# A change to a kernel

A Trainium2 kernel in raw Bass. Each change is traced through the code before it is run; then its result is given, and at the end why.

## The inputs

From the reference program:

~~~python
kernel_name = 'mk_gnn_preln_d1_gnn_r8_a946c1'
~~~

The reference program's inputs, by name, type and shape:

~~~text
x: float32 [12500, 256]
src: int32 [212500]
dst: int32 [212500]
L0_gnn_g0: float32 [256]
L0_gnn_b0: float32 [256]
L0_gnn_W1a: float32 [256, 256]
L0_gnn_b1a: float32 [256]
L0_gnn_g1: float32 [256]
L0_gnn_bt1: float32 [256]
L0_gnn_W1b: float32 [256, 256]
L0_gnn_b1b: float32 [256]
L0_gnn_W2a: float32 [256, 256]
L0_gnn_b2a: float32 [256]
L0_gnn_g2: float32 [256]
L0_gnn_bt2: float32 [256]
L0_gnn_W2b: float32 [256, 256]
L0_gnn_b2b: float32 [256]
~~~

## The kernel

This version passes the check below. Lines that stand in the diff are not repeated here, as marked.

~~~python
from contextlib import ExitStack
import concourse.bass as bass
from concourse import mybir
P = 128
N = 12500
D = 256
E = 212500
KC = D // P
LN_EPS = 1e-5
BN_EPS = 1e-5
NB = (N + P - 1) // P
NPAD = NB * P
# ... lines 13 to 18 stand in the diff
TAIL = E - (NG - 1) * GE
NS = NG + NB - 1
R = 4
RW = 272
NC_G = (NG + P - 1) // P
F32 = mybir.dt.float32
I32 = mybir.dt.int32
ALU = mybir.AluOpType
ACT = mybir.ActivationFunctionType
def build(nc, x, src, dst, g0, b0, W1a, b1a, g1, bt1, W1b, b1b, W2a, b2a, g2, bt2, W2b, b2b, out):
    tables = [nc.dram_tensor(f"node_rows_{i}", (NPAD, D), F32, kind="Internal").ap() for i in range(2)]
    layers = [(W1a, b1a, g1, bt1, W1b, b1b), (W2a, b2a, g2, bt2, W2b, b2b)]
    ctx = ExitStack()
    with ctx:
        def sb(name, shape, dt=F32):
            return ctx.enter_context(nc.sbuf_tensor(name, shape, dt))
        def pb(name, shape):
# ... lines 36 to 45 stand in the diff
        onehot = sb("onehot", [P, 2, G, P])
        iota_row = sb("iota_row", [P, P])
        part_col = sb("part_col", [P, 1])
        ident = sb("ident", [P, P])
        ones = sb("ones", [P, P])
        block_start = sb("block_start", [P, NB])
        block_starts_next = sb("block_starts_next", [P, NB - 1])
        walk_iota = sb("walk_iota", [P, NS])
        group_no = sb("group_no", [P, NC_G])
        group_dst_i = sb("group_dst_i", [P, NC_G], I32)
        group_dst = sb("group_dst", [P, NC_G])
        passed = sb("passed", [P, NB - 1])
        first_block = sb("first_block", [P, NC_G])
# ... lines 59 to 78 stand in the diff
        bn_shift = sb("bn_shift", [P, KC])
        bn_var = sb("bn_var", [P, KC])
        bn_root = sb("bn_root", [P, KC])
# ... lines 82 to 88 stand in the diff
        agg_ps = [pb(f"agg_ps{i}", [P, 512]) for i in range(2)]
# ... lines 90 to 96 stand in the diff
        setup_done = sem("setup_done")
        setup_products = sem("setup_products")
        walk_ready = sem("walk_ready")
        ln_step = sem("ln_step")
        waits_passed = sem("waits_passed")
        newton_step = sem("newton_step")
        ln_measured = sem("ln_measured")
        ln_scaled = sem("ln_scaled")
        ln_rooted = sem("ln_rooted")
        bn_rooted = sem("bn_rooted")
# ... lines 107 to 123 stand in the diff
        bn_step = sem("bn_step")
        bn_inverted = sem("bn_inverted")
        bn_fold = sem("bn_fold")
        act_ready = sem("act_ready")
        y_done = sem("y_done")
        y_biased = sem("y_biased")
        y_out = sem("y_out")
# ... lines 131 to 141 stand in the diff
            first = (NCH - 1) * CH * P
            cut = first + (CH - 1) * P
            return ((dram[first:cut, :].rearrange("(k p) f -> p k f", p=P), sbuf[:, 0:CH - 1, :]),
                    (dram[cut:N, :], sbuf[0:LAST, CH - 1, :]))
        def x_slot(i):
# ... lines 147 to 175 stand in the diff
                sp.dma_start(group_dst_i[0:n, c:c + 1], firsts.rearrange("(p j) -> p j", j=1),
                             allow_slow_non_contiguous=True).then_inc(edges_loaded, 16)
            for i, (wa, _, _, _, wb, bb) in enumerate(layers):
                sp.dma_start(w_a[i][:, :, :], wa.rearrange("(k p) f -> p k f", p=P)).then_inc(consts_loaded, 16)
                sp.dma_start(w_b[i][:, :, :], wb.rearrange("(k p) f -> p k f", p=P)).then_inc(consts_loaded, 16)
                sp.dma_start(bias_b[i][:, :], bb.partition_broadcast(P)).then_inc(consts_loaded, 16)
# ... lines 182 to 223 stand in the diff
            load_again(1, 1)
            with sp.Fori(0, NCH // 2 - 2) as i:
                for j in range(2):
                    sp.wait_ge(y_out, i * (2 * CH) + (NB + (j + 1) * CH))
                    sp.dma_start(dram_chunk(out, i * 2 + j), chunk_of(i * 2 + j)).then_inc(out_stored, 16)
                    load_again(i * 2 + (j + 2), j)
            for c in range(NCH - 4, NCH):
                sp.wait_ge(y_out, NB + (c + 1) * CH)
                if c < NCH - 1:
                    sp.dma_start(dram_chunk(out, c), chunk_of(c)).then_inc(out_stored, 16)
                if c == NCH - 4:
                    load_again(NCH - 2, 0)
                if c == NCH - 3:
                    for dram, sbuf in short_chunk(x, x_slot(1)):
                        sp.dma_start(sbuf, dram).then_inc(x_again[1], 16)
            for dram, sbuf in short_chunk(out, chunk_of(NCH - 1)):
                sp.dma_start(dram, sbuf).then_inc(out_stored, 16)
# ... lines 241 to 249 stand in the diff
            pool.iota(block_start[:, :], [[P, NB]], base=0, channel_multiplier=0, allow_small_or_imprecise_dtypes=True)
            pool.iota(group_no[:, :], [[P, NC_G]], base=0, channel_multiplier=1, allow_small_or_imprecise_dtypes=True)
            pool.iota(walk_iota[:, :], [[1, NS]], base=0, channel_multiplier=0, allow_small_or_imprecise_dtypes=True)
            pool.memset(ones[:, :], 1.0)
            pool.memset(degree[:, :], 1.0)
# ... lines 255 to 276 stand in the diff
            mm.then_inc(setup_products, 1)
            pe.wait_ge(setup_done, 7 + 2 * NC_G)
            for c in range(NC_G):
                mm = pe.matmul(set_ps[0:1, c * P:(c + 1) * P], group_step[:, c:c + 1], ident[:, :],
                               start=(c == 0), stop=(c == NC_G - 1), skip_group_check=True)
            mm.then_inc(setup_products, 1)
            def transpose_block(n, par):
                pe.wait_ge(node_major_ready, n + 1)
                pe.wait_ge(transpose_read, n + 1)
                for k in range(KC):
                    mm = pe.transpose(tr_ps[par][:, k * P:(k + 1) * P], node_major[:, par, k * P:(k + 1) * P], ident[:, :])
                mm.then_inc(transposed, 1)
            with pe.Fori(0, NB // 2) as i:
                for j in range(2):
                    transpose_block(i * 2 + j, j)
            pe.wait_ge(bn_step, BN + 1)
            for v in range(2):
                for k in range(KC):
                    mm = pe.matmul(set_ps[:, (v * KC + k) * P:(v * KC + k + 1) * P], ones[:, :], diag[:, v, k, :],
                                   start=(v + k == 0), stop=(v + k == KC), skip_group_check=True)
# ... lines 297 to 305 stand in the diff
                    for t in range(G):
                        mm = pe.matmul(agg_ps[par][:, 0:width], onehot[:, par, t, :],
# ... lines 308 to 336 stand in the diff
                        m = i * 2 + (layer * NB + j)
                        pe.wait_ge(act_ready, m + 1)
                        pe.wait_ge(y_biased, m + 1)
                        for k in range(KC):
                            mm = pe.matmul(mm_ps[j][:, 0:D], feat_major[:, j, k, :], w_b[layer][:, k, :],
                                           start=(k == 0), stop=(k == KC - 1))
                        mm.then_inc(y_done, 1)
# ... lines 344 to 385 stand in the diff
                    copy_block(i * 2 + j, i * 2 + j, j)
            act.wait_ge(consts_loaded, 16 * CONST_DMAS)
# ... lines 388 to 423 stand in the diff
                        for k in range(KC):
# ... lines 425 to 437 stand in the diff
            dve.sem_inc(sums_added, 2)
            dve.sem_inc(transpose_read, 2)
            dve.sem_inc(y_biased, 2)
            def inverse_root(r, half, var, root, before, done):
                dve.reciprocal(r, root).then_inc(newton_step, 1)
                dve.wait_ge(newton_step, before + 1)
                dve.scalar_tensor_tensor(half, var, -0.5, r, ALU.mult, ALU.mult).then_inc(newton_step, 1)
                dve.wait_ge(newton_step, before + 2)
# ... lines 446 to 484 stand in the diff
            setup(dve.tensor_scalar(block_starts_next[:, :], block_start[:, 0:NB - 1], float(P), None, ALU.add))
            setup(dve.tensor_copy(group_dst[:, :], group_dst_i[:, :]))
            for c in range(NC_G):
                dve.wait_ge(setup_done, done)
                setup(dve.tensor_scalar(passed[:, :], block_starts_next[:, :], group_dst[:, c:c + 1], 0.0,
                                        ALU.is_le, ALU.add, accum_out=first_block[:, c:c + 1]))
            dve.wait_ge(setup_done, done)
            setup(dve.scalar_tensor_tensor(group_step[:, :], group_no[:, :], 0.0, first_block[:, :], ALU.is_gt, ALU.mult))
            dve.wait_ge(setup_done, done)
            setup(dve.tensor_tensor(group_step[:, :], group_step[:, :], group_no[:, :], ALU.add))
            dve.wait_ge(setup_done, done)
            for c in range(NC_G):
                setup(dve.tensor_scalar(reached[:, c, :], walk_iota[:, :], group_step[:, c:c + 1], None, ALU.is_ge))
            dve.wait_ge(setup_products, 1)
            setup(dve.tensor_scalar(step_group[:, :], set_ps[0:1, 0:NS], -1.0, None, ALU.add))
# ... lines 500 to 509 stand in the diff
                measure(lambda k: tr_ps[par][:, k * P:(k + 1) * P], b, width).then_inc(transpose_read, 1)
            with dve.Fori(0, NB // 2 - 1) as i:
                for j in range(2):
                    measure_h(i * 2 + j, j, P)
            measure_h(NB - 2, 0, P)
# ... lines 515 to 521 stand in the diff
                dve.tensor_scalar(bn_var[:, :], bn_mv[:, :, 1], BN_EPS, None, ALU.add).then_inc(bn_step, 1)
                dve.wait_ge(bn_rooted, which + 1)
                inverse_root(bn_rstd[:, :], bn_half[:, :], bn_var[:, :], bn_root[:, :], 3 * (NCH + which), bn_inverted)
                dve.wait_ge(bn_inverted, which + 1)
                dve.tensor_tensor(bn_scale[:, :], bn_rstd[:, :], gamma, ALU.mult).then_inc(bn_step, 1)
                dve.wait_ge(bn_step, base + 3)
                dve.scalar_tensor_tensor(bn_shift[:, :], bn_mv[:, :, 0], -1.0, bn_scale[:, :], ALU.mult, ALU.mult
                                         ).then_inc(bn_fold, 1)
                dve.wait_ge(bn_fold, which + 1)
                dve.tensor_tensor(bn_shift[:, :], bn_shift[:, :], beta, ALU.add).then_inc(bn_step, 1)
                dve.wait_ge(bn_step, base + 4)
            dve.wait_ge(consts_loaded, 16 * CONST_DMAS)
            dve.wait_ge(transpose_read, NB + 2)
            scale_and_shift(0, vec[:, 0, :], vec[:, 1, :])
            for v, column in enumerate((bn_scale, bn_shift)):
                for k in range(KC):
                    ins = dve.tensor_scalar(diag[:, v, k, :], ident[:, :], column[:, k:k + 1], None, ALU.mult)
            ins.then_inc(bn_step, 1)
            dve.wait_ge(setup_products, 3)
            dve.tensor_copy(affine_rows[:, :, :].rearrange("p v f -> p (v f)"), set_ps[:, :]).then_inc(setup_done, 1)
            done += 1
# ... lines 543 to 549 stand in the diff
                        block_start[:, bass.ds(b, 1)],
# ... lines 551 to 596 stand in the diff
                        par, b = u % 2, i * (2 * CH) + u
                        if layer == 1 and u == 0:
                            dve.wait_ge(x_again[0], i * 16 + 16)
                        if layer == 1 and u == CH:
                            dve.wait_ge(x_again[1], x_odd)
                        dve.wait_ge(y_done, b + (first + 3))
                        dve.tensor_tensor(pre_relu[:, par, :], mm_ps[par][:, 0:D], bias_b[layer][:, :], ALU.add
                                          ).then_inc(y_biased, 1)
                        dve.wait_ge(y_biased, b + (first + 3))
                        if layer == 0:
                            dve.tensor_scalar(block_of(b), pre_relu[:, par, :], 0.0, None, ALU.max).then_inc(y_out, 1)
                        else:
                            dve.scalar_tensor_tensor(block_of(b), pre_relu[:, par, :], 0.0, x_slot(u // CH)[:, u % CH, :],
                                                     ALU.max, ALU.add).then_inc(y_out, 1)
                with dve.Fori(0, NCH // 2 - 1) as i:
                    finish(i, i * 16 + 16)
                finish(NCH // 2 - 1, (NCH // 2 + 1) * 16)
            for layer in range(2):
                walk(layer)
                dense(layer)
_INS = ["x", "src", "dst"] + [f"L0_gnn_{n}" for n in
                              ("g0", "b0", "W1a", "b1a", "g1", "bt1", "W1b", "b1b", "W2a", "b2a", "g2", "bt2", "W2b", "b2b")]
def kernel(**inputs):
    import numpy as np
    import concourse.bacc as bacc
    from concourse.bass_utils import run_bass_kernel_spmd
    nc = bacc.Bacc("TRN2", target_bir_lowering=False, num_devices=1)
    arrays, aps = {}, []
    for name in _INS:
        a = np.ascontiguousarray(inputs[name])
        arrays[f"in_{name}"] = a
        aps.append(nc.dram_tensor(f"in_{name}", a.shape, mybir.dt.from_np(a.dtype), kind="ExternalInput").ap())
    out = nc.dram_tensor("out_0", (N, D), F32, kind="ExternalOutput").ap()
    build(nc, *aps, out)
    r = run_bass_kernel_spmd(nc, [arrays], core_ids=[0])
    return r.results[0]["out_0"]
~~~

## The check

Each version is built for the chip and then run in the instruction-level simulator with its race detector on. The run must end, and the outputs must be finite and agree with the reference within bounds. A version can fail by a data race, a semaphore race, a deadlock, NaN or inf, wrong values, a read of memory that it has not written, or a refusal by the build. The simulator fills memory that was never written with NaN and refuses most reads of bytes that still belong to an earlier tile.

## Change 1, to the kernel above

~~~diff
--- before.py
+++ after.py
@@ -13,6 +13,7 @@
 LAST = N - (NB - 1) * P
 CH = 7
 NCH = NB // CH
+LB = NCH // 2
 G = 8
 GE = G * P
 NG = (E + GE - 1) // GE
@@ -36,10 +37,9 @@
             return ctx.enter_context(nc.psum_tensor(name, shape, F32))
         def sem(name):
             return ctx.enter_context(nc.semaphore(name))
-        acc = sb("acc", [P, NB * D])
+        acc = sb("acc", [P, (NB + 1) * D])
         degree = sb("degree", [P, NB])
         rows = sb("rows", [P, R * G * RW])
-        src_all = sb("src_all", [P, NG * G], I32)
         dst_int = sb("dst_int", [P, NG * G], I32)
         dst_all = sb("dst_all", [P, NG * G])
         src_stage = sb("src_stage", [P, R * G], I32)
@@ -59,20 +59,22 @@
         group_step = sb("group_step", [P, NC_G])
         reached = sb("reached", [P, NC_G, NS])
         step_group = sb("step_group", [1, NS], I32)
+        step_block = sb("step_block", [1, NS], I32)
         step_slot = sb("step_slot", [1, NS], I32)
+        step_ends = sb("step_ends", [1, NS], I32)
         group_first_step = sb("group_first_step", [1, NC_G * P], I32)
         w_a = [sb(f"w_a{i}", [P, KC, D]) for i in range(2)]
         w_b = [sb(f"w_b{i}", [P, KC, D]) for i in range(2)]
         vec = sb("vec", [P, 8, KC])
         bias_b = [sb(f"bias_b{i}", [P, D]) for i in range(2)]
         ln_stats = sb("ln_stats", [P, CH, 6])
-        ln_mv = sb("ln_mv", [P, 2, CH, 2])
-        ln_var = sb("ln_var", [P, 2, CH])
-        ln_root = sb("ln_root", [P, 2, CH])
+        ln_mv = sb("ln_mv", [P, LB, CH, 2])
+        ln_var = sb("ln_var", [P, LB, CH])
+        ln_root = sb("ln_root", [P, LB, CH])
         ln_half = sb("ln_half", [P, CH])
-        ln_scale = sb("ln_scale", [P, 2, CH])
-        ln_bias = sb("ln_bias", [P, 2, CH])
-        bn_stats = sb("bn_stats", [P, KC, NB * 6])
+        ln_scale = sb("ln_scale", [P, LB, CH])
+        ln_bias = sb("ln_bias", [P, LB, CH])
+        bn_stats = sb("bn_stats", [P, KC, (NB + 1) * 6])
         bn_mv = sb("bn_mv", [P, KC, 2])
         bn_rstd = sb("bn_rstd", [P, KC])
         bn_scale = sb("bn_scale", [P, KC])
@@ -82,7 +84,7 @@
         bn_half = sb("bn_half", [P, KC])
         diag = sb("diag", [P, 2, KC, P])
         affine_rows = sb("affine_rows", [P, 2, D])
-        scaled = sb("scaled", [P, 2, D])
+        scaled = sb("scaled", [P, D])
         node_major = sb("node_major", [P, 2, D])
         feat_major = sb("feat_major", [P, 2, KC, P])
         pre_relu = sb("pre_relu", [P, 2, D])
@@ -90,7 +92,7 @@
         tr_ps = [pb(f"tr_ps{i}", [P, 512]) for i in range(2)]
         mm_ps = [pb(f"mm_ps{i}", [P, 512]) for i in range(2)]
         set_ps = pb("set_ps", [P, 512])
-        x_loaded = [sem(f"x_loaded{i}") for i in range(2)]
+        x_loaded = [sem(f"x_loaded{i}") for i in range(LB)]
         edges_loaded = sem("edges_loaded")
         consts_loaded = sem("consts_loaded")
         pool_consts = sem("pool_consts")
@@ -107,17 +109,19 @@
         ln_ready = sem("ln_ready")
         h_ready = sem("h_ready")
         table_stored = sem("table_stored")
-        src_staged = sem("src_staged")
+        src_staged = [sem(f"src_staged{i}") for i in range(R)]
         slot_landed = [sem(f"slot_landed{i}") for i in range(R)]
         groups_ready = sem("groups_ready")
-        groups_free = sem("groups_free")
         onehot_ready = sem("onehot_ready")
         steps_done = sem("steps_done")
         sums_added = sem("sums_added")
         node_major_ready = sem("node_major_ready")
         transposed = sem("transposed")
         transpose_read = sem("transpose_read")
-        scaled_ready = sem("scaled_ready")
+        sum_scaled = sem("sum_scaled")
+        sum_ready = sem("sum_ready")
+        sum_transposed = sem("sum_transposed")
+        sum_taken = sem("sum_taken")
         z_done = sem("z_done")
         z_kept = sem("z_kept")
         z_measured = sem("z_measured")
@@ -131,11 +135,11 @@
         x_again = [sem(f"x_again{i}") for i in range(2)]
         out_stored = sem("out_stored")
         def block_of(b):
-            return acc[:, bass.ds(b * D, D)]
+            return acc[:, bass.ds(b * D + D, D)]
         def half_block(b, k):
-            return acc[:, bass.ds(b * D + k * P, P)]
+            return acc[:, bass.ds(b * D + (D + k * P), P)]
         def chunk_of(c):
-            return acc[:, bass.ds(c * (CH * D), CH * D)].rearrange("p (k f) -> p k f", f=D)
+            return acc[:, bass.ds(c * (CH * D) + D, CH * D)].rearrange("p (k f) -> p k f", f=D)
         def dram_chunk(dram, c):
             return dram[bass.ds(c * (CH * P), CH * P), :].rearrange("(k p) f -> p k f", p=P)
         def short_chunk(dram, sbuf):
@@ -147,29 +151,31 @@
             return rows[:, i * CH * D:(i + 1) * CH * D].rearrange("p (k f) -> p k f", f=D)
         def at(table, i):
             return table[0:1, bass.ds(i, 1)]
-        EDGE_DMAS = 2 * (1 + (TAIL // G > 0) + (TAIL % G > 0)) + NC_G
+        TAIL_DMAS = (TAIL // G > 0) + (TAIL % G > 0)
+        EDGE_DMAS = 1 + TAIL_DMAS + NC_G
         CONST_DMAS = 6 + 8
-        PREP_COUNT = 4
         BN = 4
         block = ctx.enter_context(nc.Block())
         @block.sync
         def _(sp):
-            def load_x(c, i):
-                sp.dma_start(chunk_of(c), dram_chunk(x, c)).then_inc(x_loaded[i], 16)
-            load_x(0, 0)
-            load_x(1, 1)
+            for c in range(LB):
+                sp.dma_start(chunk_of(c), dram_chunk(x, c)).then_inc(x_loaded[c], 16)
             sp.wait_ge(pool_consts, 1)
             full, q, r = (NG - 1) * GE, TAIL // G, TAIL % G
-            for dram, table in ((src, src_all), (dst, dst_int)):
-                sp.dma_start(table[:, 0:(NG - 1) * G].rearrange("p (g j) -> p g j", j=G),
-                             dram[0:full].rearrange("(g p j) -> p g j", p=P, j=G)).then_inc(edges_loaded, 16)
-                last = table[:, (NG - 1) * G:NG * G]
+            def load_tail(dram, last, done):
                 if q:
-                    sp.dma_start(last[0:q, :], dram[full:full + q * G].rearrange("(p j) -> p j", j=G)
-                                 ).then_inc(edges_loaded, 16)
+                    sp.dma_start(last[0:q, :], dram[full:full + q * G].rearrange("(p j) -> p j", j=G)).then_inc(done, 16)
                 if r:
-                    sp.dma_start(last[q:q + 1, 0:r], dram[full + q * G:E].rearrange("(p j) -> p j", p=1)
-                                 ).then_inc(edges_loaded, 16)
+                    sp.dma_start(last[q:q + 1, 0:r], dram[full + q * G:E].rearrange("(p j) -> p j", p=1)).then_inc(done, 16)
+            for c in range(LB - 1):
+                sp.wait_ge(x_loaded[c], 16)
+                sp.dma_start(chunk_of(LB + c), dram_chunk(x, LB + c)).then_inc(x_loaded[c], 16)
+            sp.wait_ge(x_loaded[LB - 1], 16)
+            for dram, sbuf in short_chunk(x, chunk_of(NCH - 1)):
+                sp.dma_start(sbuf, dram).then_inc(x_loaded[LB - 1], 16)
+            sp.dma_start(dst_int[:, 0:(NG - 1) * G].rearrange("p (g j) -> p g j", j=G),
+                         dst[0:full].rearrange("(g p j) -> p g j", p=P, j=G)).then_inc(edges_loaded, 16)
+            load_tail(dst, dst_int[:, (NG - 1) * G:NG * G], edges_loaded)
             for c in range(NC_G):
                 n = min(P, NG - c * P)
                 firsts = dst[c * P * GE:c * P * GE + (n - 1) * GE + 1:GE]
@@ -182,42 +188,45 @@
             for i, v in enumerate((g0, b0, b1a, g1, bt1, b2a, g2, bt2)):
                 sp.dma_start(vec[:, i, :], v.rearrange("(k p) -> p k", p=P),
                              allow_slow_non_contiguous=True).then_inc(consts_loaded, 16)
+            def stage(g, slot):
+                sp.dma_start(src_stage[:, slot * G:(slot + 1) * G],
+                             src[bass.ds(g * GE, GE)].rearrange("(p j) -> p j", j=G)).then_inc(src_staged[slot], 16)
             def store_rows(t, c, done, count):
                 sp.wait_ge(done, count)
                 sp.dma_start(dram_chunk(tables[t], c), chunk_of(c)).then_inc(table_stored, 16)
-            with sp.Fori(0, NCH // 2 - 2) as i:
-                for j in range(2):
-                    store_rows(0, i * 2 + j, h_ready, i * 2 + (j + 1))
-                    load_x(i * 2 + (j + 2), j)
-            store_rows(0, NCH - 4, h_ready, NCH - 3)
-            load_x(NCH - 2, 0)
-            store_rows(0, NCH - 3, h_ready, NCH - 2)
-            sp.wait_ge(pool_consts, 2)
-            for dram, sbuf in short_chunk(x, chunk_of(NCH - 1)):
-                sp.dma_start(sbuf, dram).then_inc(x_loaded[1], 16)
-            store_rows(0, NCH - 2, h_ready, NCH - 1)
-            store_rows(0, NCH - 1, h_ready, NCH)
+            for slot in range(R):
+                stage(slot, slot)
+            with sp.Fori(0, NCH) as c:
+                store_rows(0, c, h_ready, c + 1)
             def ring(layer):
-                def group(i, j, free):
+                def group(i, j, refill):
                     sp.wait_ge(slot_landed[j], i * (16 * G) + (layer * (NG // R) + 1) * 16 * G)
                     sp.sem_inc(groups_ready, 1)
-                    if free:
+                    if refill:
                         first = sp.value_load(at(group_first_step, i * R + j), min_val=1, max_val=NS - 1)
                         sp.wait_ge(steps_done, first + layer * NS)
-                        sp.sem_inc(groups_free, 1)
+                        refill(i, j)
+                def usual(i, j):
+                    stage(i * R + (j - 1 + R), (j - 1) % R)
+                def tail(i, j):
+                    load_tail(src, src_stage[:, (R - 1) * G:R * G], src_staged[R - 1])
                 for j in range(R):
-                    group(0, j, j > 0)
-                with sp.Fori(1, NG // R) as i:
+                    group(0, j, usual if j else None)
+                with sp.Fori(1, NG // R - 1) as i:
                     for j in range(R):
-                        group(i, j, True)
-                sp.wait_ge(steps_done, (layer + 1) * NS)
-                sp.sem_inc(groups_free, 1)
+                        group(i, j, usual)
+                group(NG // R - 1, 0, tail)
+                for j in range(1, R):
+                    group(NG // R - 1, j, None)
             sp.wait_ge(walk_ready, 1)
-            sp.sem_inc(groups_free, R)
             ring(0)
+            sp.wait_ge(steps_done, NS)
+            for slot in range(R):
+                stage(slot, slot)
             with sp.Fori(0, NCH) as c:
                 store_rows(1, c, y_out, c * CH + CH)
             ring(1)
+            sp.wait_ge(steps_done, 2 * NS)
             def load_again(c, i):
                 sp.dma_start(x_slot(i), dram_chunk(x, c)).then_inc(x_again[i], 16)
             load_again(0, 0)
@@ -241,9 +250,9 @@
             sp.wait_ge(out_stored, 16 * (NCH + 1))
         @block.gpsimd
         def _(pool):
-            pool.memset(src_all[:, (NG - 1) * G:NG * G], 0)
             pool.memset(dst_int[:, (NG - 1) * G:NG * G], -1)
-            pool.memset(group_dst_i[:, :], NPAD).then_inc(pool_consts, 1)
+            pool.memset(group_dst_i[:, :], NPAD)
+            pool.memset(block_of(-1), 0.0)
             pool.memset(block_of(NB - 1), 0.0).then_inc(pool_consts, 1)
             pool.iota(iota_row[:, :], [[1, P]], base=0, channel_multiplier=0, allow_small_or_imprecise_dtypes=True)
             pool.iota(part_col[:, :], [[1, 1]], base=0, channel_multiplier=1, allow_small_or_imprecise_dtypes=True)
@@ -255,22 +264,26 @@
             pool.memset(rows[:, :].rearrange("p (t w) -> p t w", w=RW)[:, :, D:D + 1], 1.0).then_inc(pool_consts, 1)
             def gather(layer):
                 pool.wait_ge(table_stored, 16 * NCH * (layer + 1))
-                with pool.Fori(0, NG // R) as i:
+                def slot_of(slot, staged):
+                    pool.wait_ge(src_staged[slot], staged)
+                    pool.sem_inc(waits_passed, 1)
+                    for t in range(slot * G, (slot + 1) * G):
+                        pool.indirect_dma_start(
+                            rows[:, t * RW:t * RW + D], None, tables[layer][:, :],
+                            bass.IndirectOffsetOnAxis(src_stage[:, t:t + 1], 0)).then_inc(slot_landed[slot], 16)
+                before = [layer * (NG // R + (TAIL_DMAS - 1 if slot == R - 1 else 0)) * 16 for slot in range(R)]
+                with pool.Fori(0, NG // R - 1) as i:
                     for slot in range(R):
-                        pool.wait_ge(src_staged, i * R + (layer * NG + slot + 1))
-                        pool.sem_inc(waits_passed, 1)
-                        for t in range(slot * G, (slot + 1) * G):
-                            pool.indirect_dma_start(
-                                rows[:, t * RW:t * RW + D], None, tables[layer][:, :],
-                                bass.IndirectOffsetOnAxis(src_stage[:, t:t + 1], 0)).then_inc(slot_landed[slot], 16)
+                        slot_of(slot, i * 16 + (before[slot] + 16))
+                for slot in range(R):
+                    slot_of(slot, before[slot] + (NG // R - 1 + (TAIL_DMAS if slot == R - 1 else 1)) * 16)
             gather(0)
             gather(1)
         @block.tensor
         def _(pe):
             pe.sem_inc(transposed, 2)
-            pe.sem_inc(z_done, 2)
             pe.sem_inc(y_done, 2)
-            pe.wait_ge(pool_consts, 3)
+            pe.wait_ge(pool_consts, 2)
             pe.wait_ge(setup_done, 6 + 2 * NC_G)
             for c in range(NC_G):
                 mm = pe.matmul(set_ps[0:1, 0:NS], ones[:, 0:1], reached[:, c, :], start=(c == 0), stop=(c == NC_G - 1))
@@ -297,9 +310,9 @@
             mm.then_inc(setup_products, 1)
             def walk(layer):
                 width = D + 1 if layer == 0 else D
-                def step(s, par):
+                def step(s, par, after):
+                    slot = pe.value_load(at(step_slot, s), min_val=0, max_val=R - 1)
                     group = pe.value_load(at(step_group, s), min_val=0, max_val=NG - 1)
-                    slot = pe.value_load(at(step_slot, s), min_val=0, max_val=R - 1)
                     pe.wait_ge(sums_added, s + (layer * NS + 1))
                     pe.wait_ge(onehot_ready, s + (layer * NS + 1))
                     pe.wait_ge(groups_ready, group + (layer * NG + 1))
@@ -308,29 +321,27 @@
                                        rows[:, bass.ds(slot * (G * RW) + t * RW, width)],
                                        start=(t == 0), stop=(t == G - 1))
                     mm.then_inc(steps_done, 1)
+                    if after:
+                        ended = pe.value_load(at(step_ends, s - 1), min_val=0, max_val=1)
+                        with pe.If(ended == 1):
+                            first_product(pe.value_load(at(step_block, s), min_val=1, max_val=NB - 1))
+                def first_product(block_done):
+                    pe.wait_ge(sum_ready, block_done + layer * NB)
+                    for k in range(KC):
+                        mm = pe.transpose(tr_ps[0][:, k * P:(k + 1) * P], node_major[:, 0, k * P:(k + 1) * P], ident[:, :])
+                    mm.then_inc(sum_transposed, 1)
+                    pe.wait_ge(sum_taken, block_done + layer * NB)
+                    for o in range(KC):
+                        for k in range(KC):
+                            mm = pe.matmul(mm_ps[0][:, o * P:(o + 1) * P], w_a[layer][:, k, o * P:(o + 1) * P],
+                                           feat_major[:, 0, k, :], start=(o == 0 and k == 0),
+                                           stop=(o == KC - 1 and k == KC - 1), skip_group_check=True)
+                    mm.then_inc(z_done, 1)
+                step(0, 0, False)
                 with pe.Fori(0, NS // 2) as i:
                     for j in range(2):
-                        step(i * 2 + j, j)
-                step(NS - 1, (NS - 1) % 2)
-            def first_product(layer):
-                def multiply(m, par):
-                    pe.wait_ge(transpose_read, m + (NB + 3))
-                    pe.wait_ge(z_kept, m + 1)
-                    for o in range(KC):
-                        for k in range(KC):
-                            mm = pe.matmul(mm_ps[par][:, o * P:(o + 1) * P], w_a[layer][:, k, o * P:(o + 1) * P],
-                                           feat_major[:, par, k, :], start=(o == 0 and k == 0),
-                                           stop=(o == KC - 1 and k == KC - 1), skip_group_check=True)
-                    mm.then_inc(z_done, 1)
-                n = (layer + 1) * NB
-                transpose_block(n, 0)
-                with pe.Fori(0, NB // 2 - 1) as i:
-                    for j in range(2):
-                        transpose_block(i * 2 + (n + j + 1), 1 - j)
-                        multiply(i * 2 + (layer * NB + j), j)
-                transpose_block(n + NB - 1, 1)
-                multiply((layer + 1) * NB - 2, 0)
-                multiply((layer + 1) * NB - 1, 1)
+                        step(i * 2 + (j + 1), 1 - j, True)
+                first_product(NB)
             def second_product(layer):
                 with pe.Fori(0, NB // 2) as i:
                     for j in range(2):
@@ -344,42 +355,32 @@
             pe.wait_ge(consts_loaded, 16 * CONST_DMAS)
             for layer in range(2):
                 walk(layer)
-                first_product(layer)
                 second_product(layer)
         @block.scalar
         def _(act):
-            act.sem_inc(z_kept, 2)
-            def stage(layer, g, slot):
-                act.wait_ge(groups_free, g + (layer * NG + 1))
-                act.copy(src_stage[:, slot * G:(slot + 1) * G], src_all[:, bass.ds(g * G, G)]).then_inc(src_staged, 1)
+            act.sem_inc(z_kept, 1)
             def copy_block(b, n, par):
                 act.wait_ge(transposed, n + 1)
                 act.copy(node_major[:, par, :], block_of(b)).then_inc(node_major_ready, 1)
-            def ln_root_of(c, j):
-                act.wait_ge(ln_measured, c + 1)
-                act.activation(ln_root[:, j, :], ln_var[:, j, :], ACT.Sqrt).then_inc(ln_rooted, 1)
-            def normalize(i, j):
-                act.wait_ge(ln_ready, i * 2 + (j + 1))
-                for k in range(CH):
-                    b = i * (2 * CH) + (j * CH + k)
+            def ln_root_of(i, k):
+                act.wait_ge(ln_measured, i * LB + (k + 1))
+                act.activation(ln_root[:, k, :], ln_var[:, k, :], ACT.Sqrt).then_inc(ln_rooted, 1)
+            def normalize(i, k):
+                act.wait_ge(ln_ready, i * LB + (k + 1))
+                for u in range(CH):
+                    b = i * (LB * CH) + (k * CH + u)
                     ins = act.activation(block_of(b), block_of(b), ACT.Relu,
-                                         bias=ln_bias[:, j, k:k + 1], scale=ln_scale[:, j, k:k + 1])
+                                         bias=ln_bias[:, k, u:u + 1], scale=ln_scale[:, k, u:u + 1])
                 ins.then_inc(h_ready, 1)
-            ln_root_of(0, 0)
-            with act.Fori(0, NCH // 2 - 1) as i:
-                ln_root_of(i * 2 + 1, 1)
-                normalize(i, 0)
-                ln_root_of(i * 2 + 2, 0)
-                normalize(i, 1)
-            ln_root_of(NCH - 1, 1)
-            normalize(NCH // 2 - 1, 0)
-            normalize(NCH // 2 - 1, 1)
+            with act.Fori(0, 2) as i:
+                for k in range(LB):
+                    ln_root_of(i, k)
+                    if k:
+                        normalize(i, k - 1)
+                normalize(i, LB - 1)
             def bn_root_of(which):
                 act.wait_ge(bn_step, which * BN + (which > 0) + 2)
                 act.activation(bn_root[:, :], bn_var[:, :], ACT.Sqrt).then_inc(bn_rooted, 1)
-            act.wait_ge(edges_loaded, 16 * EDGE_DMAS)
-            for slot in range(R):
-                stage(0, slot, slot)
             act.wait_ge(h_ready, NCH)
             with act.Fori(0, NB // 2) as i:
                 for j in range(2):
@@ -388,36 +389,17 @@
             bn_root_of(0)
             def dense(layer):
                 bias_a = vec[:, 2 + 3 * layer, :]
-                def take(b, par):
-                    act.wait_ge(transposed, b + ((layer + 1) * NB + 3))
+                with act.Fori(0, NB) as b:
+                    act.wait_ge(sum_transposed, b + (layer * NB + 1))
+                    act.copy(feat_major[:, 0, :, :].rearrange("p k f -> p (k f)"), tr_ps[0][:, 0:D]).then_inc(sum_taken, 1)
                     act.wait_ge(z_done, b + (layer * NB + 1))
-                    act.copy(feat_major[:, par, :, :].rearrange("p k f -> p (k f)"), tr_ps[par][:, 0:D]
-                             ).then_inc(transpose_read, 1)
-                def keep(b, par):
-                    act.wait_ge(z_done, b + (layer * NB + 3))
                     for k in range(KC):
-                        ins = act.activation(half_block(b, k), mm_ps[par][:, k * P:(k + 1) * P], ACT.Identity,
+                        ins = act.activation(half_block(b, k), mm_ps[0][:, k * P:(k + 1) * P], ACT.Identity,
                                              bias=bias_a[:, k:k + 1])
                     ins.then_inc(z_kept, 1)
-                def ahead(b, par):
-                    if layer == 1:
-                        copy_block(b, b + 2 * NB, par)
-                if layer == 1:
-                    act.wait_ge(sums_added, 2 * NS + 2)
-                ahead(0, 0)
-                ahead(1, 1)
-                take(0, 0)
-                with act.Fori(0, NB // 2 - 1) as i:
-                    for j in range(2):
-                        ahead(i * 2 + (j + 2), j)
-                        take(i * 2 + (j + 1), 1 - j)
-                        keep(i * 2 + j, j)
-                take(NB - 1, 1)
-                keep(NB - 2, 0)
-                keep(NB - 1, 1)
                 bn_root_of(layer + 1)
                 act.wait_ge(bn_step, (2 + layer) * BN + 1)
-                act.wait_ge(z_kept, (layer + 1) * NB + 2)
+                act.wait_ge(z_kept, (layer + 1) * NB + 1)
                 with act.Fori(0, NB // 2) as i:
                     for j in range(2):
                         act.wait_ge(y_done, i * 2 + (layer * NB + j + 1))
@@ -425,13 +407,7 @@
                             ins = act.activation(feat_major[:, j, k, :], half_block(i * 2 + j, k), ACT.Relu,
                                                  bias=bn_shift[:, k:k + 1], scale=bn_scale[:, k:k + 1])
                         ins.then_inc(act_ready, 1)
-            with act.Fori(1, NG // R) as i:
-                for slot in range(R):
-                    stage(0, i * R + slot, slot)
             dense(0)
-            with act.Fori(0, NG // R) as i:
-                for slot in range(R):
-                    stage(1, i * R + slot, slot)
             dense(1)
         @block.vector
         def _(dve):
@@ -446,39 +422,37 @@
                 dve.tensor_tensor(half, half, r, ALU.mult).then_inc(newton_step, 1)
                 dve.wait_ge(newton_step, before + 3)
                 dve.scalar_tensor_tensor(r, half, 1.5, r, ALU.add, ALU.mult).then_inc(done, 1)
-            def ln_measure(i, j, c, loaded):
-                dve.wait_ge(x_loaded[j], loaded)
-                for k in range(CH):
-                    ins = dve.bn_stats(ln_stats[:, k, :], block_of(i * (2 * CH) + (j * CH + k)))
+            def ln_measure(i, k):
+                dve.wait_ge(x_loaded[k], i * (32 if k == LB - 1 else 16) + 16)
+                for u in range(CH):
+                    ins = dve.bn_stats(ln_stats[:, u, :], block_of(i * (LB * CH) + (k * CH + u)))
                 ins.then_inc(ln_step, 1)
-                dve.wait_ge(ln_step, c * 2 + 1)
+                dve.wait_ge(ln_step, i * (2 * LB) + (2 * k + 1))
                 dve.sem_inc(waits_passed, 1)
-                for k in range(CH):
-                    ins = dve.bn_aggr(ln_mv[:, j, k, :], ln_stats[:, k, :])
+                for u in range(CH):
+                    ins = dve.bn_aggr(ln_mv[:, k, u, :], ln_stats[:, u, :])
                 ins.then_inc(ln_step, 1)
-                dve.wait_ge(ln_step, c * 2 + 2)
-                dve.tensor_scalar(ln_var[:, j, :], ln_mv[:, j, :, 1], LN_EPS, None, ALU.add).then_inc(ln_measured, 1)
-            def ln_finish(j, c):
-                dve.wait_ge(ln_rooted, c + 1)
-                inverse_root(ln_scale[:, j, :], ln_half[:, :], ln_var[:, j, :], ln_root[:, j, :], c * 3, ln_scaled)
-                dve.wait_ge(ln_scaled, c + 1)
-                dve.scalar_tensor_tensor(ln_bias[:, j, :], ln_mv[:, j, :, 0], -1.0, ln_scale[:, j, :], ALU.mult, ALU.mult
+                dve.wait_ge(ln_step, i * (2 * LB) + (2 * k + 2))
+                dve.tensor_scalar(ln_var[:, k, :], ln_mv[:, k, :, 1], LN_EPS, None, ALU.add).then_inc(ln_measured, 1)
+            def ln_finish(i, k):
+                dve.wait_ge(ln_rooted, i * LB + (k + 1))
+                inverse_root(ln_scale[:, k, :], ln_half[:, :], ln_var[:, k, :], ln_root[:, k, :],
+                             i * (3 * LB) + 3 * k, ln_scaled)
+                dve.wait_ge(ln_scaled, i * LB + (k + 1))
+                dve.scalar_tensor_tensor(ln_bias[:, k, :], ln_mv[:, k, :, 0], -1.0, ln_scale[:, k, :], ALU.mult, ALU.mult
                                          ).then_inc(ln_ready, 1)
-            ln_measure(0, 0, 0, 16)
-            with dve.Fori(0, NCH // 2 - 1) as i:
-                ln_measure(i, 1, i * 2 + 1, i * 16 + 16)
-                ln_finish(0, i * 2)
-                ln_measure(i + 1, 0, i * 2 + 2, i * 16 + 32)
-                ln_finish(1, i * 2 + 1)
-            ln_measure(NCH // 2 - 1, 1, NCH - 1, (NCH // 2 + 1) * 16)
-            ln_finish(0, NCH - 2)
-            ln_finish(1, NCH - 1)
+            with dve.Fori(0, 2) as i:
+                for k in range(LB):
+                    ln_measure(i, k)
+                    if k:
+                        ln_finish(i, k - 1)
+                ln_finish(i, LB - 1)
             done = 0
             def setup(ins):
                 nonlocal done
                 ins.then_inc(setup_done, 1)
                 done += 1
-            dve.wait_ge(pool_consts, 3)
+            dve.wait_ge(pool_consts, 2)
             dve.wait_ge(edges_loaded, 16 * EDGE_DMAS)
             setup(dve.tensor_scalar(ident[:, :], iota_row[:, :], part_col[:, 0:1], None, ALU.is_equal))
             setup(dve.tensor_copy(dst_all[:, :], dst_int[:, :]))
@@ -500,10 +474,15 @@
             dve.wait_ge(setup_products, 2)
             dve.tensor_copy(group_first_step[:, :], set_ps[0:1, 0:NC_G * P])
             dve.wait_ge(setup_done, done)
+            setup(dve.tensor_tensor(step_ends[:, 0:NS - 1], step_group[:, 0:NS - 1], step_group[:, 1:NS], ALU.subtract))
+            dve.memset(step_ends[:, NS - 1:NS], 1)
+            dve.tensor_tensor(step_block[:, :], walk_iota[0:1, :], step_group[:, :], ALU.subtract)
+            dve.wait_ge(setup_done, done)
+            dve.tensor_scalar(step_ends[:, 0:NS - 1], step_ends[:, 0:NS - 1], 1.0, None, ALU.add)
             dve.tensor_scalar(step_slot[:, :], step_group[:, :], R - 1, None, ALU.bitwise_and).then_inc(walk_ready, 1)
             def measure(half, b, width):
                 for k in range(KC):
-                    ins = dve.bn_stats(bn_stats[:, k, bass.ds(b * 6, 6)], half(k)[:, 0:width])
+                    ins = dve.bn_stats(bn_stats[:, k, bass.ds(b * 6 + 6, 6)], half(k)[:, 0:width])
                 return ins
             def measure_h(b, par, width):
                 dve.wait_ge(transposed, b + 3)
@@ -515,7 +494,7 @@
             measure_h(NB - 1, 1, LAST)
             def scale_and_shift(which, gamma, beta):
                 for k in range(KC):
-                    ins = dve.bn_aggr(bn_mv[:, k, :], bn_stats[:, k, :])
+                    ins = dve.bn_aggr(bn_mv[:, k, :], bn_stats[:, k, 6:(NB + 1) * 6])
                 ins.then_inc(bn_step, 1)
                 base = which * BN + (which > 0)
                 dve.wait_ge(bn_step, base + 1)
@@ -543,7 +522,7 @@
             def walk(layer):
                 def place(s, par):
                     group = dve.value_load(at(step_group, s), min_val=0, max_val=NG - 1)
-                    b = nc.s_assert_within(s - group, 0, NB - 1, skip_runtime_bounds_check_because="the walk ends at the last block")
+                    b = dve.value_load(at(step_block, s), min_val=0, max_val=NB - 1)
                     dve.scalar_tensor_tensor(
                         onehot[:, par, :, :],
                         dst_all[:, bass.ds(group * G, G)].unsqueeze(2).to_broadcast([P, G, P]),
@@ -551,46 +530,38 @@
                         iota_row[:, :].unsqueeze(1).to_broadcast([P, G, P]),
                         ALU.subtract, ALU.is_equal).then_inc(onehot_ready, 1)
                 def add(s, par):
-                    group = dve.value_load(at(step_group, s), min_val=0, max_val=NG - 1)
-                    b = nc.s_assert_within(s - group, 0, NB - 1, skip_runtime_bounds_check_because="the walk ends at the last block")
+                    b = dve.value_load(at(step_block, s), min_val=0, max_val=NB - 1)
                     dve.wait_ge(steps_done, s + (layer * NS + 1))
                     dve.wait_ge(sums_added, s + (layer * NS + 2))
                     if layer == 0:
                         dve.tensor_tensor(degree[:, bass.ds(b, 1)], degree[:, bass.ds(b, 1)],
                                           agg_ps[par][:, D:D + 1], ALU.add)
                     dve.tensor_tensor(block_of(b), block_of(b), agg_ps[par][:, 0:D], ALU.add).then_inc(sums_added, 1)
+                    ended = dve.value_load(at(step_ends, s), min_val=0, max_val=1)
+                    with dve.If(ended == 1):
+                        dve.wait_ge(z_kept, b + (layer * NB + 1))
+                        measure(lambda k: half_block(b - 1, k), b - 1, P)
+                        dve.wait_ge(sums_added, s + (layer * NS + 3))
+                        if layer == 0:
+                            dve.tensor_tensor(scaled[:, :], block_of(b), affine_rows[:, 0, :], ALU.mult).then_inc(sum_scaled, 1)
+                            dve.wait_ge(sum_scaled, b + 1)
+                            dve.scalar_tensor_tensor(node_major[:, 0, :], affine_rows[:, 1, :], degree[:, bass.ds(b, 1)],
+                                                     scaled[:, :], ALU.mult, ALU.add).then_inc(sum_ready, 1)
+                        else:
+                            dve.tensor_scalar(node_major[:, 0, :], block_of(b), 1.0, None, ALU.mult).then_inc(sum_ready, 1)
+                if layer == 0:
+                    dve.wait_ge(setup_done, done)
                 place(0, 0)
                 with dve.Fori(0, NS // 2) as i:
                     for j in range(2):
                         place(i * 2 + (j + 1), 1 - j)
                         add(i * 2 + j, j)
                 add(NS - 1, (NS - 1) % 2)
+                dve.wait_ge(z_kept, (layer + 1) * NB + 1)
+                measure(lambda k: half_block(NB - 1, k), NB - 1, LAST).then_inc(z_measured, 1)
             def dense(layer):
                 first = layer * NB
-                def affine(b, par):
-                    dve.tensor_tensor(scaled[:, par, :], block_of(b), affine_rows[:, 0, :], ALU.mult
-                                      ).then_inc(scaled_ready, 1)
-                    dve.wait_ge(transposed, b + (NB + 1))
-                    dve.wait_ge(scaled_ready, b + 1)
-                    dve.scalar_tensor_tensor(node_major[:, par, :], affine_rows[:, 1, :], degree[:, bass.ds(b, 1)],
-                                             scaled[:, par, :], ALU.mult, ALU.add).then_inc(node_major_ready, 1)
-                def measure_z(b, width):
-                    dve.wait_ge(z_kept, b + (first + 3))
-                    measure(lambda k: half_block(b, k), b, width).then_inc(z_measured, 1)
-                dve.wait_ge(sums_added, (layer + 1) * NS + 2)
-                if layer == 0:
-                    dve.wait_ge(setup_done, done)
-                    affine(0, 0)
-                with dve.Fori(0, NB // 2 - 1) as i:
-                    for j in range(2):
-                        if layer == 0:
-                            affine(i * 2 + (j + 1), 1 - j)
-                        measure_z(i * 2 + j, P)
-                if layer == 0:
-                    affine(NB - 1, 1)
-                measure_z(NB - 2, P)
-                measure_z(NB - 1, LAST)
-                dve.wait_ge(z_measured, first + NB)
+                dve.wait_ge(z_measured, layer + 1)
                 scale_and_shift(layer + 1, vec[:, 3 + 3 * layer, :], vec[:, 4 + 3 * layer, :])
                 def finish(i, x_odd):
                     for u in range(2 * CH):
~~~

### Trace

1. Inventory, in diff order.
   - Constants: `LB = 7`. With N=12500: NB=98, NCH=14, NG=208, TAIL=532, NS=305, LAST=84, NC_G=2.
   - SBUF: `acc` and `bn_stats` gain a leading block. `src_all` goes. `step_block` and `step_ends` arrive. The LN buffers go from 2 slots to 7. `scaled` is halved.
   - Semaphores: 7 `x_loaded`, 4 `src_staged`, and `sum_scaled`, `sum_ready`, `sum_transposed`, `sum_taken`. `groups_free` and `scaled_ready` go.
   - SP: x loads come in two rounds, and SP stages `src` straight from DRAM in the ring.
   - Pool: `block_of(-1)` is zeroed, `pool_consts` has two increments, and waits are per slot.
   - PE: the first product moves into the walk under an `If`, on `tr_ps[0]` and `mm_ps[0]`.
   - ACT: LN over 7 slots, one loop for the first product, no staging.
   - DVE: LN over 7 slots, the step tables, and measuring and scaling inside `add`.

2. Space. Removed: 6656 B of `src_all` and 1024 B of `scaled`. Added: 1024 (`acc`), 2440 (step tables), 840 (LN), 48 (`bn_stats`). The net is 3328 B less. PSUM keeps 7 banks. Chunk 13 ends at 13·1792+256+1792 = 25344 = 99·256, the exact end of `acc`.

3. x loads. Do the targets match? Slots 0..5 get 16, then 32. Slot 6 gets 16, then two short DMAs, so 48. DVE waits `i * (32 if k == LB - 1 else 16) + 16`, giving 16/32 and 16/48. SP waits for 16 before reusing each semaphore, so two DMAs meant for different waits never overlap on it. The short chunk follows `pool_consts` ≥ 1, now attached to the memset of block 97. The earlier memsets of `dst_int`, `group_dst_i` and block -1 precede it on every Q7 core, so that count covers them.

4. LN slot reuse. Can `ln_finish(1,k)` overwrite `ln_scale[k]` while ACT still normalizes (0,k)? It waits `ln_rooted` ≥ 7+k+1. That root is queued on ACT behind `normalize(0,6)`, and ScalarE is strict FIFO. In the other direction, ACT rewrites `ln_root[k]` only after `ln_measured` ≥ 8+k, which DVE signals after `ln_finish(0,k)`. `ln_step` runs 14i+2k+1 and +2; `newton_step` starts at 21i+3k and reaches 42, matching `3 * (NCH + which)` for which=0. `h_ready` rises in chunk order 0..13.

5. Edge counts. `EDGE_DMAS` = 1+2+2 = 5, and SP issues one full dst load, two tail pieces and two loads of firsts.

6. Step tables. `step_group` was counted by `setup` and waited for before `step_ends` is formed. The raw difference is 0 when the block advances and -1 when the group does; after the second wait, 1.0 is added, giving 1 or 0. Group starts are strictly increasing steps, so the group moves by at most one. Element 304 is memset to 1. `step_block` is s−group: 0 at s=0, 304−207=97 at the end. Both operands of the new subtraction start at partition 0. PE's later reads lie behind `bn_step` ≥ 5, signalled by a later DVE instruction. DVE's own loads lie behind `dve.wait_ge(setup_done, done)` before `place(0, 0)`, whose last count is the later `affine_rows` copy. PE's older waits, 6+2·NC_G and 7+2·NC_G, precede the new increment and keep their meaning.

7. Source ring. Four stages fill groups 0..3. Group g's iteration waits until the steps before g's first are done, so g−1 is finished, then stages g+3 in slot (g−1)%4. At i=0, j=1: group 4 in slot 0. At i=1, j=0: group 7 in slot 3. At i=50, j=3: group 206 in slot 2. At i=51, j=0: the tail, 207, in slot 3. The old indices were consumed, as SP has seen `slot_landed` for g−1. Slots 0..2 receive 52 DMAs per layer and slot 3 receives 51+2=53. Pool's last waits are 52·16 and 53·16, and `before` for layer 1 is 832 or 848. These agree.

8. Is the tail slot unwritten beyond 532 edges? It keeps group 203's indices, all valid and written. Their destinations are -1 from the `dst_int` memset, so the one-hot is zero, and the gathered rows are finite. For layer 1, `sp.wait_ge(steps_done, NS)` precedes restaging. `rows` is reused by `load_again` only after `steps_done` ≥ 2·NS.

9. PE in the walk. s=0 runs alone with par 0. The loop then gives s=1 par 1, s=2 par 0, up to s=304 par 0, matching DVE's parity. After step s, `step_ends[s-1]` is tested and the number of finished blocks is `step_block[s]`. The final `first_product(NB)` handles block 97, so 98 products run per layer.

10. Possible cycle: DVE `add(s)` ending block b waits `z_kept` ≥ b+1+98·layer, meaning b products kept beyond the initial 1. The product of b−1 is issued after the step following its end, at most s. It needs `sum_ready` = b, given in an earlier `add`. That following step needs its one-hot, placed before that `add`, and its group, which SP releases from `steps_done` raised before PE's conditional. ACT at that point is in the dense loop with `sum_transposed`. For b=0 the initial increment suffices. No cycle appears at the first, a middle or the last block.

11. Only one parity is used, with explicit waits removed: does PE overwrite `mm_ps[0]` before ACT reads it? `sum_ready` for block b comes after DVE's `z_kept` wait for b−1, so the read is complete. The same chain covers `tr_ps[0]`, `node_major[:, 0]` and `scaled`. `feat_major[:, 0]` is rewritten after ACT's previous `z_done`. From setup, `measure_h` waits for every transpose and DVE waits `transpose_read` ≥ NB+2. In layer 1, DVE's `finish` reads of `mm_ps[0]` precede its `sum_ready`. Second-product writes follow `act_ready`, after the last z. PSUM banks are therefore not shared at one time.

12. Accumulator hazards. The sum is read after `sums_added` ≥ s+3+NS·layer, which is the initial 2 plus adds 0..s. The degree add precedes it on DVE. `scaled` is fenced by `sum_scaled` ≥ b+1. ACT overwrites block b only after its sum was consumed. Table stores of both layers finish before any gather, hence before any step or add.

13. Block -1. At b=0, `half_block(b - 1, k)` starts at column 0 or 128, zeroed by Pool behind `pool_consts` ≥ 2. Its statistics land in columns 0..5, and `bn_aggr` reads `6:(NB + 1) * 6`. Block 96 is measured when 97 ends; block 97 is measured after `z_kept` ≥ 99 or 197 with width 84. `z_measured` is then 1 or 2, as `dense` expects.

14. Balance. Counts, slots and parities close, and the arithmetic is that of the former kernel. The riskiest new access is the reuse of `mm_ps[0]` and `node_major[:, 0]` on a single parity; `dve.wait_ge(z_kept, b + (layer * NB + 1))` ahead of `sum_ready` closes it. What remains is how the builder takes `If` inside `Fori` and a subtraction mixing fp32 and int32 inputs, and nothing printed speaks against either. The forecast is a pass.

Verdict before the run: it passes the check (chance of passing: 85 in 100).

### Result

The version passed the check.

## Why change 1 passed

A near version failed with a data race:

~~~text
RaceCondition: Single-core race (core 0)
WRITE(rows) without proper synchronization with prior op READ(rows) which is PE instruction #6405, but this WRITE is only synchronized with PE instructions through #6398. The current op is SDMA packets on HWDGE queue of SP (qSPDynamicHW) engines 0,1,2,3,4,5,6,7,8,9,10,11,12,13,14,15 (#480 on engine 0).
Prior Instruction I-1703 :  PE Matmult out=[dt.float32@agg_ps0_set:[[512, 128], [1, 256]]] in=[dt.float32@rows_set:R[PE_tmp_1701][[8704, 128], [1, 256]], dt.float32@onehot_set:[[2048, 128], [1, 128]]] start_tensor_calc=True stop_tensor_calc=False tile_size=(128, 128) tile_position=(0, 0) 
[cut]
~~~

From that version to this one:

~~~diff
--- before.py
+++ after.py
@@ -227,4 +227,5 @@
                 store_rows(1, c, y_out, c * CH + CH)
             ring(1)
+            sp.wait_ge(steps_done, 2 * NS)
             def load_again(c, i):
                 sp.dma_start(x_slot(i), dram_chunk(x, c)).then_inc(x_again[i], 16)
~~~

The place most easily broken is the end of `ring(1)`, where SP goes on to `load_again`, a write of `x` into `x_slot(i)`, which is a view of `rows`. Inside the ring SP waits on `steps_done` only where a refill is passed. The last such wait is at group 204 (i=51, j=0, `tail`), and it shows the steps up to group 203 done. Groups 205 to 207 are called with `None` and wait only on `slot_landed`, which says that gathers landed and nothing about PE's reads of these groups. `x_slot(0)` lies in columns 0..1791, inside slot 0, which group 204 reads; `x_slot(1)`, columns 1792..3583, reaches into slot 1, which group 205 reads. `sp.wait_ge(steps_done, 2 * NS)` = 610 covers every read.

The near version lacks exactly that line. Its message has SP's HWDGE write of `rows` synchronized with PE only through #6398, while the read is #6405: a matmul into `agg_ps0` of width 256, so layer 1. The writer is likely `load_again(0, 0)` or `load_again(1, 1)`; the message does not name the line. The kernel before the change was protected by `sp.wait_ge(steps_done, (layer + 1) * NS)` at the end of `ring`.

The rule comes from the code and the message: a landed gather does not order its readers. The Trainium skill's page on DMA adds that any semaphore wait happens on the issuing sequencer, so SP must wait before it issues.

The trace in hindsight. The forecast was right. Step 12's "Table stores of both layers finish before any gather" holds only layer by layer: the stores of layer 1 come after the gathers of layer 0, and Pool's wait on `table_stored` orders each layer's gathers behind that layer's own stores. Step 8 decided the point that the near version breaks: "`rows` is reused by `load_again` only after `steps_done` ≥ 2·NS", with 2·305 = 610. It gives the line but not why the ring alone falls short, namely that groups 205 to 207 carry no PE wait; step 14 ranks `mm_ps[0]` as the riskiest access instead. Steps 7, 10 and 11 recount correctly: group 206 into slot 2, the tail into slot 3, 53 DMAs on slot 3, and one kept product per block before the next sum. Step 14 left open the `If` inside `Fori` and the subtraction of int32 from fp32; the build and the simulator accept both. The pass settles nothing about the chip.

To carry over. When a ring's last slots lose their reader wait because nothing refills them, check the next writer of the same memory, here a load into a view of `rows`: it must be ordered after the final read, here by the wait on `steps_done`, as the gather's landing count does not cover the reads.
